# A change to a kernel

A Trainium2 kernel in raw Bass. Each change is traced through the code before it is run; then its result is given, and at the end why.

## The inputs

The reference program's inputs, by name, type and shape:

~~~text
x: float32 [8, 64, 256, 256]
L0_conv_weight_real: float32 [64, 64, 32, 32]
L0_conv_weight_imag: float32 [64, 64, 32, 32]
L1_conv_weight: float32 [64, 16, 3, 3]
L1_conv_bias: float32 [64]
L2_conv_kernel: float32 [7, 7]
L3_conv_w_in: float32 [384, 64]
L3_conv_w_dw: float32 [384, 1, 3, 3]
L3_conv_fft_filter: float32 [384, 1, 1, 8, 5]
L3_conv_w_out: float32 [64, 192]
~~~

## The kernel

This version passes the check below. Parts that the changes do not touch are left out, as marked.

~~~python
import numpy as np
import concourse.bass as bass
from concourse import mybir
from contextlib import ExitStack
FP32 = mybir.dt.float32
ALU = mybir.AluOpType
ACT = mybir.ActivationFunctionType
C, H, W = 64, 256, 256
P = 128
GROUPS = 32
MODES = 32
EPS = 1e-5
BANK = 512
CT = 8
# ... lines 15 to 23 left out
    def sbuf(self, name, shape):
        return self.stack.enter_context(self.nc.sbuf_tensor(f"{self.name}_{name}", shape, FP32))
    def psum(self, name, shape):
        return self.stack.enter_context(self.nc.psum_tensor(f"{self.name}_{name}", shape, FP32))
    def sem(self, name):
        return self.stack.enter_context(self.nc.semaphore(f"{self.name}_{name}"))
# ... lines 30 to 54 left out
        step = s.sem("step")
# ... lines 56 to 128 left out
def spectral_forward(nc, x, consts, moments, modes_in, B):
    K2 = 2 * MODES
    NX = 4
# ... lines 132 to 156 left out
            def load(b, t):
                for half in range(2):
                    src = x[b, t * CT:(t + 1) * CT, half * P:(half + 1) * P, :].rearrange("c h w -> h c w")
                    sp.dma_start(x_tile[t % NX][:, half, :, :], src).then_inc(x_loaded[t % NX], 16)
# ... lines 161 to 235 left out
def spectral_mix(nc, w_real, w_imag, stats_dram, modes_in, modes_out, B):
    MC = 4 * MODES
    NCH = MODES * MODES // MC
    MB = BANK // C
    NB = MC // MB
    with Stage(nc, "mix") as s:
        norm = s.sbuf("norm", [P, B, 2])
        scale = s.sbuf("scale", [P, 2, B])
# ... lines 244 to 250 left out
        step = s.sem("step")
# ... lines 252 to 348 left out
        y_stored = [s.sem(f"y_stored{i}") for i in range(4)]
# ... lines 350 to 362 left out
        def rows_of(t, b, i, dram):
            return dram[b * 2 + i, t * CT:(t + 1) * CT, :, :].rearrange("c (f h) w -> f h c w", f=2)
# ... lines 365 to 497 left out
DILATIONS = (1, 6, 12, 18)
GROUP = C // len(DILATIONS)
SLOTS = P // GROUP
RUN = SLOTS - 2
# ... lines 502 to 513 left out
    for i, (_, last) in enumerate(dilated_rows(d)):
        last = min(last, RUN)
# ... lines 516 to 527 left out
def dilated_conv(nc, x, y, taps_dram, bias_dram, stats_dram, slot_masks, moments, B):
    NG = len(DILATIONS)
    NX = 3
    PAIR = BANK // W
# ... lines 532 to 567 left out
    with Stage(nc, "dil") as s:
        raw = [s.sbuf(f"raw{i}", [P, LARGEST, W]) for i in range(NX)]
        normed = [s.sbuf(f"normed{i}", [P, LARGEST, W + 2 * MARGIN]) for i in range(NX)]
        taps = s.sbuf("taps", [P, NG, 3, P])
        bias = s.sbuf("bias", [P, NG])
# ... lines 573 to 577 left out
        ps = [s.psum(f"ps{i}", [P, PAIR, W]) for i in range(8)]
# ... lines 579 to 618 left out
            def load(b, c):
                for src, dst in transfers(x, b, c, loads):
                    sp.dma_start(dst, src).then_inc(loaded[c % NX], 16)
            def store(b, c):
                for dst, src in transfers(y, b, c, stores):
                    sp.dma_start(dst, src).then_inc(stored[c % NX], 16)
# ... lines 625 to 627 left out
            def image(b, first, last):
                for c in range(NC):
                    sp.wait_ge(out_ready, b * NC + c + 1)
                    store(b, c)
                    if c + AHEAD < NC or not last:
                        if c > 0:
                            sp.wait_ge(stored[(c - 1) % NX], finished(stores, b, c - 1))
                        elif not first:
                            sp.wait_ge(stored[NX - 1], finished(stores, b - 1, NC - 1))
                        if c + AHEAD < NC:
                            load(b, c + AHEAD)
                        else:
                            load(b + 1, c + AHEAD - NC)
# ... lines 641 to 653 left out
        def _(act):
            act.wait_ge(kinds_ready, 1)
            with act.Fori(0, B) as b:
                for c, (g, c0, c1) in enumerate(chunks):
# ... lines 658 to 662 left out
                    while j < c1:
# ... lines 664 to 667 left out
                        last = nc.scalar.activation(normed[i][:, j - c0:end - c0, MARGIN:MARGIN + W],
                                                    raw[i][:, j - c0:end - c0, :], ACT.Identity,
                                                    scale=scale[:, 0:1], bias=scale[:, 1:2])
# ... lines 671 to 694 left out
        def _(dve):
# ... lines 696 to 707 left out
            with dve.Fori(0, B) as b:
                m = 0
                for c, (g, c0, c1) in enumerate(chunks):
                    for _, j0, j1 in items[c]:
                        dve.wait_ge(item_done, b * NI + m + 1 + NI)
                        here = raw[c % NX][:, j0 - c0:j1 - c0, :]
# ... lines 714 to 731 left out
def dilated_constants():
    slot = np.arange(P) // GROUP
    pair = np.arange(P) % GROUP // 2
    first, last = np.meshgrid(np.arange(SLOTS), np.arange(SLOTS), indexing="ij")
# ... lines 736 to 738 left out
        for part, (j0, j1, last) in enumerate(dilated_parts(d)):
# ... lines 740 to 745 left out
def depthwise_mish(nc, x, y, consts, kernel_all, kernel_halo, stats_dram, moments, B):
    NS, NU = 4, 4
    UC = CT // 2
    HALO = (0, 32)
    with Stage(nc, "dw") as s:
# ... lines 751 to 753 left out
        edge = [s.sbuf(f"edge{i}", [P, CT, W]) for i in range(2)]
# ... lines 755 to 767 left out
        ps = [s.psum(f"ps{i}", [P, UC, W]) for i in range(NU)]
# ... lines 769 to 771 left out
        step = s.sem("step")
        x_loaded = [s.sem(f"x_loaded{i}") for i in range(NS)]
        y_stored = [s.sem(f"y_stored{i}") for i in range(NS)]
# ... lines 775 to 777 left out
        conv_done = s.sem("conv_done")
# ... lines 779 to 784 left out
        chain = s.sem("chain")
        unit_free = s.sem("unit_free")
        y_ready = s.sem("y_ready")
# ... lines 788 to 795 left out
        def rows_of(dram, b, t):
            return dram[b, t * CT:(t + 1) * CT, :, :].rearrange("c (f h) w -> f h c w", f=2)
# ... lines 798 to 805 left out
        def _(sp):
# ... lines 807 to 809 left out
            def load(b, t, first=False):
                n = t % NS
                if not first:
                    sp.wait_ge(y_stored[n], b * (32 * NT // NS) + 32 * (t // NS))
                for half in range(2):
                    sp.dma_start(x_tile[n][:, half, :, :], rows_of(x, b, t)[half]).then_inc(x_loaded[n], 16)
                sp.dma_start(norm[n][:, :, :], stats_dram[b, t * CT:(t + 1) * CT, :].partition_broadcast(P)
                             ).then_inc(x_loaded[n], 16)
# ... lines 818 to 820 left out
            def image(b, first, last):
                for t in range(NT):
                    sp.wait_ge(y_ready, b * NT + t + 1)
                    for half in range(2):
                        sp.dma_start(rows_of(y, b, t)[half], x_tile[t % NS][:, half, :, :]
                                     ).then_inc(y_stored[t % NS], 16)
                    nt = t + AHEAD
                    if nt < NT:
                        load(b, nt, first and nt < NS)
                    elif not last:
                        load(b + 1, nt - NT)
# ... lines 832 to 853 left out
        def _(act):
# ... lines 855 to 867 left out
            def image(b, first, last):
                for t in range(NT):
                    for u in range(NU):
                        at = b * (NT * NU) + t * NU + u
                        i = u % 2
                        act.wait_ge(cap_ready, at + 1)
                        nc.scalar.activation(power[i][:, :, :], capped[i][:, :, :], ACT.Exp).then_inc(exp_ready, 1)
                        act.wait_ge(denom_ready, at + 1)
                        nc.scalar.activation(recip[i][:, :, :], denom[i][:, :, :], ACT.Ln).then_inc(log_ready, 1)
                        act.wait_ge(log_ready, at + 1)
                        nc.scalar.activation(recip[i][:, :, :], recip[i][:, :, :], ACT.Exp, scale=-1.0
                                             ).then_inc(recip_ready, 1)
                        if u == 0 and t < NT - 1:
                            normalise(b, t + 1)
                        elif u == 0 and not last:
                            normalise(b + 1, 0)
# ... lines 884 to 908 left out
        def _(dve):
            done = [0]
            def chained(instruction):
                done[0] += 1
                instruction.then_inc(step, 1)
                dve.wait_ge(step, done[0])
# ... lines 915 to 934 left out
            nc.vector.sem_inc(unit_free, NU)
            mo = moments[:, :, :].rearrange("p (b g) k -> p b g k", b=B)
            with dve.Fori(0, B) as b:
                for t in range(NT):
# ... lines 939 to 942 left out
                    def cap(u):
                        at, _, _, i = place_of(u)
                        dve.wait_ge(conv_done, at + 1)
                        nc.vector.tensor_scalar(capped[i][:, :, :], ps[u][:, :, :], 20.0, None, ALU.min
                                                ).then_inc(cap_ready, 1)
                    def fraction(u):
# ... lines 949 to 951 left out
                        nc.vector.scalar_tensor_tensor(top, e, 2.0, e, ALU.add, ALU.mult).then_inc(numer_ready, 1)
                        dve.wait_ge(numer_ready, at + 1)
                        nc.vector.tensor_scalar(denom[i][:, :, :], top, 2.0, None, ALU.add).then_inc(denom_ready, 1)
                        nc.vector.tensor_tensor(top, ps[u][:, :, :], top, ALU.mult).then_inc(unit_free, 1)
                    def finish(u):
                        at, part, half, i = place_of(u)
                        c0 = part * UC
                        here = x_tile[n][:, half, c0:c0 + UC, :]
                        down, top, r = denom[i][:, :, :], numer[i][:, :, :], recip[i][:, :, :]
                        dve.wait_ge(recip_ready, at + 1)
                        nc.vector.tensor_tensor(down, down, r, ALU.mult).then_inc(chain, 1)
                        dve.wait_ge(chain, at * CH + 1)
                        nc.vector.scalar_tensor_tensor(down, down, 2.0, r, ALU.subtract, ALU.mult).then_inc(chain, 1)
                        dve.wait_ge(chain, at * CH + 2)
                        dve.wait_ge(unit_free, at + 1 + NU)
                        nc.vector.tensor_tensor(top, top, down, ALU.mult).then_inc(chain, 1)
                        dve.wait_ge(chain, at * CH + 3)
                        nc.vector.tensor_tensor(here, here, top, ALU.subtract).then_inc(summed, 1)
# ... lines 970 to 980 left out
                    last.then_inc(y_ready, 1)
                    dve.wait_ge(y_ready, b * NT + t + 1)
                    nc.vector.sem_inc(may_aggregate, 1)
# ... lines 984 to 992 left out
    for kw in range(KS):
# ... lines 994 to 998 left out
def mish_kernels(kernel):
    turned = kernel[::-1, ::-1]
    k_all = np.broadcast_to(turned.reshape(1, KS * KS), (P, KS * KS))
    k_halo = np.zeros((P, KS), kernel.dtype)
    for first in (0, 32):
        k_halo[first:first + KR * KS] = np.repeat(turned.T, KR, axis=0)
    return np.ascontiguousarray(k_all), k_halo
PATCH = 8
CIN = 384
def patch_filter_block(nc, x, y, consts, w_in, w_dw, filt, w_out, stats_dram, B):
    S = H // PATCH
    NB = 4
    HW_ = W // 2
# ... lines 1012 to 1028 stand in the diff
        ident32 = s.sbuf("ident32", [P, 32])
        to_freq = s.sbuf("to_freq", [P, PX])
        to_pixel = s.sbuf("to_pixel", [P, PX])
# ... lines 1032 to 1039 stand in the diff
        ps_y = s.psum("ps_y", [P, 2, BANK])
        ps_conv = s.psum("ps_conv", [P, 4, 2, W])
        consts_loaded = s.sem("consts_loaded")
# ... lines 1043 to 1097 stand in the diff
            v = dram[b].rearrange("c (q r) (k f w) -> q f c r k w", r=PATCH, k=2, f=2)
            return v[q, f]
        def rows_of(dram, b, q, parity):
            v = dram[b].rearrange("c (q r e) w -> q e c r w", e=2, r=PATCH // 2)
            return v[q, parity]
        def patches(i, k, ct, p):
            half = grid[i][:, ct, 1:PATCH + 1, 1 + k * HW_:1 + (k + 1) * HW_]
            return half.rearrange("p r (j a c) -> p a j r c", a=2, c=PATCH)[:, p]
        @block.sync
        def _(sp):
# ... lines 1108 to 1111 left out
            for f in range(2):
                hp = slice(f * C, (f + 1) * C)
                small += [(norm[hp, :, :], stats_dram.rearrange("b c k -> c b k")), (w_in_s[hp, :], w_in)]
            for dst, src in small:
                sp.dma_start(dst, src).then_inc(consts_loaded, 16)
            assert len(small) == NCONSTS
            sp.wait_ge(setup_ready, SETUPS)
            def load_in(b, q, i):
                v = x_in[i % NX]
# ... lines 1121 to 1138 stand in the diff
            def step(b, q, i, last):
# ... lines 1140 to 1158 stand in the diff
                    for i in range(NB):
                        step(b, j * NB + i, i, last)
                for q in range(S - tail, S):
                    step(b, q, q % NB, last)
            if B > 1:
# ... lines 1164 to 1171 stand in the diff
                nc.gpsimd.memset(grid[i][:, :, :, 0:1], 0.0)
                nc.gpsimd.memset(grid[i][:, :, :, W + 1:W + 2], 0.0)
            nc.gpsimd.memset(zero[:, :, :], 0.0).then_inc(setup_ready, 1)
        @block.tensor
        def _(pe):
# ... lines 1177 to 1180 left out
            def go():
                nc.tensor.sem_inc(may_start, 1)
            def turn():
# ... lines 1184 to 1189 left out
                last.then_inc(turned_done, 1)
            def transform():
                for k in range(2):
                    for j in range(NJ):
                        at = (k * NJ + j) * PX
                        for p in range(2):
                            for f in range(2):
# ... lines 1197 to 1199 left out
                                if k == 1 and j == NJ - 1:
                                    last.then_inc(spectrum_done, 1)
            def project(ps, k, j):
                for f in range(2):
                    nc.tensor.matmul(ps[:, f, 0:CIN],
                                     spectrum[f * C:(f + 1) * C, k, j, :, :].rearrange("p a b -> p (a b)"),
                                     w_in_s[f * C:(f + 1) * C, :], start=True, stop=True).then_inc(wide_done, 1)
            def invert(ps, k, ct):
                for f in range(2):
                    for j in range(NJ):
                        at = (f * NJ + j) * PX
                        for p in range(2):
                            for h in range(2):
# ... lines 1213 to 1216 left out
                                if f == 1 and j == NJ - 1:
                                    last.then_inc(grid_done, 1)
            def taps(i, ct):
                for t in range(TAPS):
                    kh, kw = divmod(t, 3)
                    for j in range(4):
                        for g in range(4):
                            gp, jp = slice(32 * g, 32 * g + 32), slice(32 * j, 32 * j + 32)
                            last = nc.tensor.matmul(ps_conv[jp, g, :, :], diag[gp, ct, t, :],
                                                    grid[i][gp, ct, 2 * j + kh:2 * j + kh + 2, kw:kw + W],
# ... lines 1227 to 1243 stand in the diff
                    n = number(made)
# ... lines 1245 to 1251 stand in the diff
                if made:
                    pe.wait_ge(wide_scaled, n * 2 + 1)
# ... lines 1254 to 1327 stand in the diff
        @block.scalar
        def _(act):
            act.wait_ge(consts_loaded, 16 * NCONSTS)
            act.wait_ge(setup_ready, SETUPS)
            def normalise(strip):
                b, q, i = strip
                m = number(strip)
                act.wait_ge(in_loaded[i % NX], 16 * S * b + q // NX * 32 + 32)
                if not (isinstance(m, int) and m == 0):
                    act.wait_ge(turned_done, m)
                nc.scalar.sem_inc(may_start, 1)
# ... lines 1339 to 1341 left out
                                     ).then_inc(normed_ready, 1)
            def turn_copy(strip):
                m = number(strip)
                act.wait_ge(turned_done, m + 1)
# ... lines 1346 to 1380 stand in the diff
                none = zero[:, :, :].broadcast_to([P, CTS, W])
                if edge(strip, 0):
                    last = nc.scalar.activation(rows(i, 0), none, ACT.Copy)
                else:
                    nc.scalar.activation(rows(i, 0), rows(before, PATCH), ACT.Copy)
                    last = nc.scalar.activation(rows(before, PATCH + 1), rows(i, 1), ACT.Copy)
                if edge(strip, S - 1):
# ... lines 1388 to 1403 stand in the diff
                    grid_copy(made, ps_x, 0, 0)
                    grid_copy(made, ps_y, 0, 1)
# ... lines 1406 to 1418 stand in the diff
                    grid_copy(made, ps_y, 1, 0)
                    grid_copy(made, ps_x, 1, 1)
                    grid_copy(made, ps_y, 1, 2)
                    halo_copies(made)
                if begun:
                    for j in range(NJ):
                        wide_copy(begun, ps_y if j % 2 else ps_x, 0, j)
            steps(act, step)
# ... lines 1427 to 1433 stand in the diff
            last.then_inc(setup_ready, 1)
# ... lines 1435 to 1529 stand in the diff
    r, c = np.meshgrid(np.arange(n), np.arange(n), indexing="ij")
    basis, spread = [], []
    for kx, ky in [(kx, ky) for ky in range(n // 2 + 1) for kx in range(n)]:
        own = ky in (0, n // 2)
# ... lines 1534 to 1537 left out
        gain = np.zeros((n, n // 2 + 1))
# ... lines 1539 to 1548 left out
def channel_order():
    h = CIN // 2
    return np.concatenate([np.r_[C * t:C * (t + 1), h + C * t:h + C * (t + 1)] for t in range(CIN // P)])
def projection_layouts(w_in, w_dw, filt, w_out):
    order = channel_order()
# ... lines 1554 to 1560 stand in the diff
        return nc.dram_tensor(name, shape, FP32, kind="Internal").ap()
    shape = [B, C, H, W]
    x1, x2, x3 = (scratch(f"x{i}", shape) for i in (1, 2, 3))
    stats = [scratch(f"norm{i}", [B, C, 2]) for i in range(4)]
# ... lines 1565 to 1585 left out
def kernel(x, L0_conv_weight_real, L0_conv_weight_imag, L1_conv_weight, L1_conv_bias, L2_conv_kernel,
# ... lines 1587 to 1589 left out
    B = x.shape[0]
    consts = {**constants(), **dilated_constants(), **mish_constants(), **patch_constants()}
    kernel_all, kernel_halo = mish_kernels(np.asarray(L2_conv_kernel))
    w_in, w_dw, filt, w_out = projection_layouts(*map(np.asarray, (L3_conv_w_in, L3_conv_w_dw, L3_conv_fft_filter,
# ... lines 1594 to 1609 left out
    build(nc, B, consts=const_aps, y=y, **ins)
    r = run_bass_kernel_spmd(nc, [{**arrays, **tables}], core_ids=[0])
    return r.results[0]["out_y"]
~~~

## The check

Each version is built for the chip and then run in the instruction-level simulator with its race detector on. The run must end, and the outputs must be finite and agree with the reference within bounds. A version can fail by a data race, a semaphore race, a deadlock, NaN or inf, wrong values, a read of memory that it has not written, or a refusal by the build. The simulator fills memory that was never written with NaN and refuses most reads of bytes that still belong to an earlier tile.

## Change 1, to the kernel above

~~~diff
--- before.py
+++ after.py
@@ -1012,17 +1012,22 @@
     PX = PATCH * PATCH
     NJ = 4
     CTS = CIN // P
+    PTS = CTS - 1
     TAPS = 9
+    CHAIN = TAPS - 1
+    HR = PATCH // 2
     NX = 2
     with Stage(nc, "l3") as s:
         x_in = [s.sbuf(f"x_in{i}", [P, PATCH, HW_]) for i in range(NX)]
-        x_res = [s.sbuf(f"x_res{i}", [P, PATCH // 2, W]) for i in range(NX)]
+        x_res = s.sbuf("x_res", [P, PATCH // 2, W])
         normed = s.sbuf("normed", [P, 2 * NJ * 2, PATCH, PATCH])
         grid = [s.sbuf(f"grid{i}", [P, CTS, PATCH + 2, W + 2]) for i in range(NB)]
         turned = s.sbuf("turned", [P, 2, NJ, P])
         spectrum = s.sbuf("spectrum", [P, 2, NJ, 2, PX])
         wide = [s.sbuf(f"wide{k}", [P, 2, NJ, CIN]) for k in range(2)]
-        gated = [s.sbuf(f"gated{t}", [P, 2, 2, W]) for t in range(CTS)]
+        gated = [[s.sbuf(f"gated{i}{t}", [P, 2, 2, W]) for t in range(PTS)] for i in range(2)]
+        acc = [s.sbuf(f"acc{h}", [P, HR, W]) for h in range(2)]
+        product = s.sbuf("product", [P, HR, W])
         norm = s.sbuf("norm", [P, B, 2])
         zero = s.sbuf("zero", [P, 1, 1])
         ident = s.sbuf("ident", [P, P])
@@ -1032,8 +1037,8 @@
         gain = s.sbuf("gain", [P, CIN])
         w_in_s = s.sbuf("w_in", [P, CIN])
         w_dw_s = s.sbuf("w_dw", [P, CTS, TAPS])
-        diag = s.sbuf("diag", [P, CTS, TAPS, 32])
-        w_out_s = s.sbuf("w_out", [P, 2 * CTS, C])
+        diag = s.sbuf("diag", [P, PTS, TAPS, 32])
+        w_out_s = s.sbuf("w_out", [P, 2 * PTS + 1, C])
         spread = x_in[0][0:40, 0, 0:P]
         filt_s = x_in[1][0:40, 0:3, :]
         ps_x = s.psum("ps_x", [P, 2, BANK])
@@ -1043,55 +1048,63 @@
         gain_done = s.sem("gain_done")
         setup_ready = s.sem("setup_ready")
         in_loaded = [s.sem(f"in_loaded{i}") for i in range(NX)]
-        res_loaded = [s.sem(f"res_loaded{i}") for i in range(NX)]
-        y_stored = [s.sem(f"y_stored{i}") for i in range(NX)]
+        res_loaded = s.sem("res_loaded")
+        y_stored = s.sem("y_stored")
         normed_ready = s.sem("normed_ready")
         may_start = s.sem("may_start")
         turned_done = s.sem("turned_done")
-        turned_act = s.sem("turned_act")
-        turned_dve = s.sem("turned_dve")
+        turned_ready = s.sem("turned_ready")
         spectrum_done = s.sem("spectrum_done")
-        spectrum_act = s.sem("spectrum_act")
-        spectrum_dve = s.sem("spectrum_dve")
+        spectrum_ready = s.sem("spectrum_ready")
         wide_done = s.sem("wide_done")
-        wide_act = s.sem("wide_act")
-        wide_dve = s.sem("wide_dve")
+        wide_ready = s.sem("wide_ready")
         wide_scaled = s.sem("wide_scaled")
         grid_done = s.sem("grid_done")
-        grid_act = s.sem("grid_act")
-        grid_dve = s.sem("grid_dve")
+        grid_ready = s.sem("grid_ready")
         halo_ready = s.sem("halo_ready")
         conv_done = s.sem("conv_done")
         gelu_ready = s.sem("gelu_ready")
         gate_ready = s.sem("gate_ready")
+        base_ready = s.sem("base_ready")
+        chain = s.sem("chain")
+        side_ready = s.sem("side_ready")
+        product_ready = s.sem("product_ready")
         out_done = s.sem("out_done")
         y_ready = s.sem("y_ready")
         block = s.block()
         WIDES, WIDE_TILES, GRIDS, GRID_TILES, SPECTRUM_TILES = 2 * NJ, 2, 2 * CTS, 4, 4
-        CONV_TILES, OUT_TILES, GELUS = 16, 8, 2 * CTS
+        CONV_TILES, OUT_TILES, GELUS = 16, 4, 2 * PTS
         NCONSTS, SETUPS = 12, 3
         def number(strip):
             return strip[0] * S + strip[1]
         def steps(eng, step):
-            step(None, None, (0, 0, 0))
-            step(None, (0, 0, 0), (0, 1, 1))
-            step(None, (0, 1, 1), (0, 2, 2))
-            def image(b, last):
+            step(None, None, None, (0, 0, 0))
+            step(None, None, (0, 0, 0), (0, 1, 1))
+            step(None, None, (0, 1, 1), (0, 2, 2))
+            def image(b, first, last):
                 def ahead(q, i, lead):
                     if isinstance(q, int) and q + lead >= S:
                         return None if last else (b + 1, q + lead - S, (i + lead) % NB)
                     return b, q + lead, (i + lead) % NB
-                with eng.Fori(0, S // NB - 1) as j:
+                def strip(q, i):
+                    before = None if first and isinstance(q, int) and q == 0 else (b, q - 1, (i - 1) % NB)
+                    step(before, (b, q, i), ahead(q, i, 2), ahead(q, i, 3))
+                if first:
                     for i in range(NB):
-                        q = j * NB + i
-                        step((b, q, i), ahead(q, i, 2), ahead(q, i, 3))
+                        strip(i, i)
+                with eng.Fori(1 if first else 0, S // NB - 1) as j:
+                    for i in range(NB):
+                        strip(j * NB + i, i)
                 for i in range(NB):
-                    q = S - NB + i
-                    step((b, q, i), ahead(q, i, 2), ahead(q, i, 3))
+                    strip(S - NB + i, i)
+                if last:
+                    step((b, S - 1, NB - 1), None, None, None)
+            image(0, True, B == 1)
+            if B > 2:
+                with eng.Fori(1, B - 1) as b:
+                    image(b, False, False)
             if B > 1:
-                with eng.Fori(0, B - 1) as b:
-                    image(b, False)
-            image(B - 1, True)
+                image(B - 1, False, True)
         def edge(strip, value):
             return isinstance(strip[1], int) and strip[1] == value
         def half_of(dram, b, q, f):
@@ -1121,18 +1134,15 @@
                 for f in range(2):
                     sp.dma_start(v[f * C:(f + 1) * C, :, :].rearrange("p r (k w) -> p r k w", k=2),
                                  half_of(x, b, q, f)).then_inc(in_loaded[i % NX], 16)
-            def load_res(b, q, i):
+            def load_res(b, q):
                 for e in range(2):
-                    sp.dma_start(x_res[i % NX][e * C:(e + 1) * C, :, :], rows_of(x, b, q, e)
-                                 ).then_inc(res_loaded[i % NX], 16)
-            def store(b, q, i):
+                    sp.dma_start(x_res[e * C:(e + 1) * C, :, :], rows_of(x, b, q, e)).then_inc(res_loaded, 16)
+            def store(b, q):
                 for e in range(2):
-                    sp.dma_start(rows_of(y, b, q, e), x_res[i % NX][e * C:(e + 1) * C, :, :]
-                                 ).then_inc(y_stored[i % NX], 16)
+                    sp.dma_start(rows_of(y, b, q, e), x_res[e * C:(e + 1) * C, :, :]).then_inc(y_stored, 16)
             for q in range(NX):
                 load_in(0, q, q)
-            for q in range(NX):
-                load_res(0, q, q)
+            load_res(0, 0)
             for q in range(NX, 5):
                 sp.wait_ge(normed_ready, q - NX + 1)
                 load_in(0, q, q)
@@ -1140,19 +1150,19 @@
                 n = b * S + q
                 def ahead(lead, load):
                     if not isinstance(q, int) or q + lead < S:
-                        load(b, q + lead, i + lead)
+                        load(b, q + lead)
                     elif not last:
-                        load(b + 1, q + lead - S, i + lead)
-                def next_in(*strip):
+                        load(b + 1, q + lead - S)
+                def next_in(b, q):
                     sp.wait_ge(normed_ready, n + 4)
-                    load_in(*strip)
-                def next_res(*strip):
-                    sp.wait_ge(y_stored[i % NX], 16 * b * S + q // NX * 32 + 32)
-                    load_res(*strip)
+                    load_in(b, q, i + 5)
+                def next_res(b, q):
+                    sp.wait_ge(y_stored, 32 * n + 32)
+                    load_res(b, q)
                 ahead(5, next_in)
                 sp.wait_ge(y_ready, n + 1)
-                store(b, q, i)
-                ahead(NX, next_res)
+                store(b, q)
+                ahead(1, next_res)
             def image(b, last):
                 tail = 2 * NB
                 with sp.Fori(0, (S - tail) // NB) as j:
@@ -1164,8 +1174,7 @@
                 with sp.Fori(0, B - 1) as b:
                     image(b, False)
             image(B - 1, True)
-            for i in range(NX):
-                sp.wait_ge(y_stored[i], 32 * (B * S // NX))
+            sp.wait_ge(y_stored, 32 * B * S)
         @block.gpsimd
         def _(pool):
             for i in range(NB):
@@ -1227,17 +1236,22 @@
                                                     start=(t == 0), stop=(t == TAPS - 1))
                             if t == TAPS - 1:
                                 last.then_inc(conv_done, 1)
-            def output():
-                for a in range(2 * CTS):
+            def output(i):
+                for a in range(2 * PTS):
                     for e in range(2):
                         for j in range(4):
                             jp = slice(32 * j, 32 * j + 32)
-                            last = nc.tensor.matmul(ps_conv[e * C:(e + 1) * C, j, 0, :], w_out_s[jp, a, :],
-                                                    gated[a // 2][jp, a % 2, e, :],
-                                                    start=(a == 0), stop=(a == 2 * CTS - 1))
-                            if a == 2 * CTS - 1:
+                            nc.tensor.matmul(ps_conv[e * C:(e + 1) * C, j, 0, :], w_out_s[jp, a, :],
+                                             gated[i % 2][a // 2][jp, a % 2, e, :], start=(a == 0), stop=False)
+                for r in range(2):
+                    for h in range(2):
+                        for e in range(2):
+                            hp = slice(h * C, (h + 1) * C)
+                            last = nc.tensor.matmul(ps_conv[e * C:(e + 1) * C, 2 * h + r, 0, :], w_out_s[hp, 2 * PTS, :],
+                                                    product[hp, 2 * r + e, :], start=False, stop=True)
+                            if r == 1:
                                 last.then_inc(out_done, 1)
-            def step(conv, made, begun):
+            def step(ended, conv, made, begun):
                 if conv:
                     q, ci = number(conv), conv[2]
                 if made:
@@ -1245,7 +1259,8 @@
                 if begun:
                     m = number(begun)
                 if conv:
-                    pe.wait_ge(y_ready, q)
+                    if not (isinstance(q, int) and q < 2):
+                        pe.wait_ge(y_ready, q - 1)
                     pe.wait_ge(halo_ready, q + (1 if edge(conv, S - 1) else 2))
                     go()
                     taps(ci, 0)
@@ -1254,74 +1269,62 @@
                     go()
                     invert(ps_x, 0, 0)
                     invert(ps_y, 0, 1)
-                    pe.wait_ge(grid_act, n * GRIDS + 1)
-                    pe.wait_ge(grid_dve, n * GRIDS + 1)
+                    pe.wait_ge(grid_ready, n * GRIDS + 1)
                     go()
                     invert(ps_x, 0, 2)
                 if begun:
                     pe.wait_ge(normed_ready, m + 1)
                     if made:
-                        pe.wait_ge(grid_act, n * GRIDS + 2)
-                        pe.wait_ge(grid_dve, n * GRIDS + 2)
+                        pe.wait_ge(grid_ready, n * GRIDS + 2)
                     go()
                     turn()
+                if made:
+                    pe.wait_ge(grid_ready, n * GRIDS + 3)
+                    go()
+                    project(ps_x, 1, 0)
+                    if begun:
+                        pe.wait_ge(turned_ready, m + 1)
+                        go()
+                    project(ps_y, 1, 1)
+                    for j in range(2, NJ):
+                        pe.wait_ge(wide_ready, n * WIDES + NJ + j - 1)
+                        go()
+                        project(ps_y if j % 2 else ps_x, 1, j)
                 if conv:
-                    pe.wait_ge(gate_ready, q * CTS + 1)
+                    pe.wait_ge(gate_ready, q * PTS + 1)
                     go()
                     taps(ci, 1)
                 if made:
-                    pe.wait_ge(grid_act, n * GRIDS + 3)
-                    pe.wait_ge(grid_dve, n * GRIDS + 3)
-                    go()
-                    project(ps_x, 1, 0)
-                    if begun:
-                        pe.wait_ge(turned_act, m + 1)
-                        pe.wait_ge(turned_dve, m + 1)
-                        go()
-                    project(ps_y, 1, 1)
-                    for j in range(2, NJ):
-                        pe.wait_ge(wide_act, n * WIDES + NJ + j - 1)
-                        pe.wait_ge(wide_dve, n * WIDES + NJ + j - 1)
-                        go()
-                        project(ps_y if j % 2 else ps_x, 1, j)
-                if conv:
-                    pe.wait_ge(gate_ready, q * CTS + 2)
-                    go()
-                    taps(ci, 2)
-                if made:
                     pe.wait_ge(wide_scaled, n * 2 + 2)
                 if begun:
-                    pe.wait_ge(turned_act, m + 1)
-                    pe.wait_ge(turned_dve, m + 1)
+                    pe.wait_ge(turned_ready, m + 1)
                     go()
                     transform()
                 if made:
                     go()
                     invert(ps_y, 1, 0)
                     if begun:
-                        pe.wait_ge(spectrum_act, m + 1)
-                        pe.wait_ge(spectrum_dve, m + 1)
+                        pe.wait_ge(spectrum_ready, m + 1)
                         go()
                     invert(ps_x, 1, 1)
-                    pe.wait_ge(grid_act, n * GRIDS + 4)
-                    pe.wait_ge(grid_dve, n * GRIDS + 4)
+                    pe.wait_ge(grid_ready, n * GRIDS + 4)
                     go()
                     invert(ps_y, 1, 2)
-                if conv:
-                    pe.wait_ge(gate_ready, q * CTS + 3)
+                if ended:
+                    a = number(ended)
+                    if conv:
+                        pe.wait_ge(gate_ready, q * PTS + 2)
+                    pe.wait_ge(product_ready, 2 * a + 2)
                     go()
-                    output()
+                    output(ended[2])
                 if begun:
                     for j in range(NJ):
                         if j >= 2:
-                            pe.wait_ge(wide_act, m * WIDES + j - 1)
-                            pe.wait_ge(wide_dve, m * WIDES + j - 1)
+                            pe.wait_ge(wide_ready, m * WIDES + j - 1)
                         elif made:
-                            pe.wait_ge(grid_act, n * GRIDS + 5 + j)
-                            pe.wait_ge(grid_dve, n * GRIDS + 5 + j)
+                            pe.wait_ge(grid_ready, n * GRIDS + 5 + j)
                         else:
-                            pe.wait_ge(spectrum_act, m + 1)
-                            pe.wait_ge(spectrum_dve, m + 1)
+                            pe.wait_ge(spectrum_ready, m + 1)
                         go()
                         project(ps_y if j % 2 else ps_x, 0, j)
             steps(pe, step)
@@ -1346,35 +1349,38 @@
                 if not (isinstance(m, int) and m == 0):
                     act.wait_ge(spectrum_done, m * SPECTRUM_TILES)
                 nc.scalar.sem_inc(may_start, 1)
-                nc.scalar.activation(turned[:, 0, :, :], ps_y[:, 0, :].rearrange("p (j c) -> p j c", j=NJ), ACT.Copy
-                                     ).then_inc(turned_act, 1)
+                nc.scalar.activation(turned[:, :, :, :], ps_y[:, :, :].rearrange("p k (j c) -> p k j c", j=NJ), ACT.Copy
+                                     ).then_inc(turned_ready, 1)
             def spectrum_copy(strip):
                 m = number(strip)
                 act.wait_ge(spectrum_done, (m + 1) * SPECTRUM_TILES)
                 if not (isinstance(m, int) and m == 0):
                     act.wait_ge(wide_done, m * (WIDES * WIDE_TILES))
                 nc.scalar.sem_inc(may_start, 1)
-                nc.scalar.activation(spectrum[:, :, :, 0, :],
-                                     ps_x[:, 0, :].rearrange("p (k j b) -> p k j b", k=2, j=NJ), ACT.Copy
-                                     ).then_inc(spectrum_act, 1)
+                nc.scalar.activation(spectrum[:, :, :, :, :].rearrange("p k j a b -> p a (k j) b"),
+                                     ps_x[:, :, :].rearrange("p a (j b) -> p a j b", b=PX), ACT.Copy
+                                     ).then_inc(spectrum_ready, 1)
             def wide_copy(strip, ps, k, j):
                 n = number(strip)
                 act.wait_ge(wide_done, (n * WIDES + k * NJ + j + 1) * WIDE_TILES)
                 if j == 0 and not (isinstance(n, int) and n == 0):
                     act.wait_ge(grid_done, ((n - 1) * GRIDS + (k + 1) * CTS) * GRID_TILES)
                 nc.scalar.sem_inc(may_start, 1)
-                nc.scalar.activation(wide[k][:, 0, j, :], ps[:, 0, 0:CIN], ACT.Copy).then_inc(wide_act, 1)
+                nc.scalar.activation(wide[k][:, :, j, :], ps[:, :, 0:CIN], ACT.Copy).then_inc(wide_ready, 1)
             def grid_copy(strip, ps, k, ct):
                 n, i = number(strip), strip[2]
+                if k + ct == 0 and not (isinstance(n, int) and n < NB):
+                    act.wait_ge(chain, (n - NB + 1) * (2 * CHAIN))
                 act.wait_ge(grid_done, (n * GRIDS + k * CTS + ct + 1) * GRID_TILES)
                 nc.scalar.sem_inc(may_start, 1)
-                nc.scalar.activation(patches(i, k, ct, 0), ps[:, 0, :].rearrange("p (j r c) -> p j r c", r=PATCH, c=PATCH),
-                                     ACT.Copy).then_inc(grid_act, 1)
+                for p in range(2):
+                    last = nc.scalar.activation(patches(i, k, ct, p),
+                                                ps[:, p, :].rearrange("p (j r c) -> p j r c", r=PATCH, c=PATCH), ACT.Copy)
+                last.then_inc(grid_ready, 1)
             def halo_copies(strip):
                 n, i = number(strip), strip[2]
                 before = (i - 1) % NB
-                act.wait_ge(grid_act, (n + 1) * GRIDS)
-                act.wait_ge(grid_dve, (n + 1) * GRIDS)
+                act.wait_ge(grid_ready, (n + 1) * GRIDS)
                 nc.scalar.sem_inc(may_start, 1)
                 def rows(g, r):
                     return grid[g][:, :, r, 1:W + 1]
@@ -1388,16 +1394,40 @@
                     last = nc.scalar.activation(rows(i, PATCH + 1), none, ACT.Copy)
                 last.then_inc(halo_ready, 1)
             def gelu(strip, ct):
-                q = number(strip)
-                if not (isinstance(q, int) and q == 0):
-                    act.wait_ge(out_done, q * OUT_TILES)
-                act.wait_ge(conv_done, (q * CTS + ct + 1) * CONV_TILES)
+                q, i = number(strip), strip[2]
+                if not (isinstance(q, int) and q < 2):
+                    act.wait_ge(out_done, (q - 1) * OUT_TILES)
+                act.wait_ge(conv_done, (q * PTS + ct + 1) * CONV_TILES)
                 nc.scalar.sem_inc(may_start, 1)
                 for a in range(2):
-                    nc.scalar.activation(gated[ct][:, a, :, :], ps_conv[:, a, :, :], ACT.Gelu).then_inc(gelu_ready, 1)
-            def step(conv, made, begun):
+                    nc.scalar.activation(gated[i % 2][ct][:, a, :, :], ps_conv[:, a, :, :], ACT.Gelu
+                                         ).then_inc(gelu_ready, 1)
+            def base(strip, h):
+                a, i = number(strip), strip[2]
+                kh, kw = divmod(TAPS - 1, 3)
+                if not (isinstance(a, int) and a == 0):
+                    act.wait_ge(product_ready, 2 * a + h - 1)
+                act.wait_ge(halo_ready, a + (1 if edge(strip, S - 1) else 2))
+                nc.scalar.sem_inc(may_start, 1)
+                nc.scalar.activation(acc[h][:, :, :], grid[i][:, PTS, h * HR + kh:h * HR + kh + HR, kw:kw + W], ACT.Identity,
+                                     scale=w_dw_s[:, PTS, TAPS - 1:TAPS], bias=zero[:, 0, :]).then_inc(base_ready, 1)
+            def side_gelu(strip, h):
+                a = number(strip)
+                if h == 0 and not (isinstance(a, int) and a == 0):
+                    act.wait_ge(out_done, a * OUT_TILES)
+                act.wait_ge(chain, (2 * a + h + 1) * CHAIN)
+                nc.scalar.sem_inc(may_start, 1)
+                if h == 0:
+                    nc.scalar.activation(acc[0][0:C, :, :], acc[0][0:C, :, :], ACT.Gelu)
+                    last = nc.scalar.activation(product[0:C, :, :], acc[0][C:P, :, :], ACT.Copy)
+                else:
+                    last = nc.scalar.activation(product[C:P, :, :], acc[1][0:C, :, :], ACT.Gelu)
+                last.then_inc(side_ready, 1)
+            def step(ended, conv, made, begun):
                 if begun:
                     normalise(begun)
+                if ended:
+                    base(ended, 1)
                 if conv:
                     gelu(conv, 0)
                 if made:
@@ -1406,13 +1436,15 @@
                     grid_copy(made, ps_x, 0, 2)
                 if begun:
                     turn_copy(begun)
-                if conv:
-                    gelu(conv, 1)
                 if made:
                     for j in range(NJ):
                         wide_copy(made, ps_y if j % 2 else ps_x, 1, j)
+                if ended:
+                    side_gelu(ended, 0)
+                    side_gelu(ended, 1)
                 if conv:
-                    gelu(conv, 2)
+                    base(conv, 0)
+                    gelu(conv, 1)
                 if begun:
                     spectrum_copy(begun)
                 if made:
@@ -1427,7 +1459,7 @@
         @block.vector
         def _(dve):
             dve.wait_ge(consts_loaded, 16 * NCONSTS)
-            for ct in range(CTS):
+            for ct in range(PTS):
                 for t in range(TAPS):
                     last = nc.vector.tensor_scalar(diag[:, ct, t, :], ident32[:, :], w_dw_s[:, ct, t:t + 1], None,
                                                    ALU.mult)
@@ -1435,95 +1467,70 @@
             dve.wait_ge(gain_done, 1)
             nc.vector.tensor_copy(gain[:, :], ps_x[:, 0, 0:CIN]).then_inc(setup_ready, 1)
             dve.wait_ge(setup_ready, SETUPS)
-            def turn_copy(strip):
-                m = number(strip)
-                dve.wait_ge(turned_done, m + 1)
-                if not (isinstance(m, int) and m == 0):
-                    dve.wait_ge(spectrum_done, m * SPECTRUM_TILES)
+            def scale(strip, k):
+                n = number(strip)
+                dve.wait_ge(wide_ready, n * WIDES + (k + 1) * NJ)
+                for f in range(2):
+                    last = nc.vector.tensor_tensor(wide[k][:, f, :, :], wide[k][:, f, :, :],
+                                                   gain[:, :].unsqueeze(1).broadcast_to([P, NJ, CIN]), ALU.mult)
+                last.then_inc(wide_scaled, 1)
+            def gate(strip, ct):
+                q, i = number(strip), strip[2]
+                for a in range(2):
+                    here = gated[i % 2][ct][:, a, :, :]
+                    dve.wait_ge(gelu_ready, q * GELUS + 2 * ct + a + 1)
+                    last = nc.vector.tensor_tensor(here, here, ps_conv[:, 2 + a, :, :], ALU.mult)
+                last.then_inc(gate_ready, 1)
+            def tap(strip, h, t):
+                a, i = number(strip), strip[2]
+                kh, kw = divmod(t, 3)
+                if t == 0:
+                    dve.wait_ge(base_ready, 2 * a + h + 1)
+                else:
+                    dve.wait_ge(chain, (2 * a + h) * CHAIN + t)
+                nc.vector.scalar_tensor_tensor(acc[h][:, :, :], grid[i][:, PTS, h * HR + kh:h * HR + kh + HR, kw:kw + W],
+                                               w_dw_s[:, PTS, t:t + 1], acc[h][:, :, :], ALU.mult, ALU.add
+                                               ).then_inc(chain, 1)
+            def multiply(strip, h):
+                a = number(strip)
+                hp = slice(h * C, (h + 1) * C)
+                dve.wait_ge(side_ready, 2 * a + h + 1)
+                nc.vector.tensor_tensor(product[hp, :, :], product[hp, :, :], acc[h][hp, :, :], ALU.mult
+                                        ).then_inc(product_ready, 1)
+            def add_x(strip):
+                n = number(strip)
+                dve.wait_ge(res_loaded, 32 * n + 32)
+                dve.wait_ge(out_done, (n + 1) * OUT_TILES)
                 nc.vector.sem_inc(may_start, 1)
-                nc.vector.tensor_copy(turned[:, 1, :, :], ps_y[:, 1, :].rearrange("p (j c) -> p j c", j=NJ)
-                                      ).then_inc(turned_dve, 1)
-            def spectrum_copy(strip):
-                m = number(strip)
-                dve.wait_ge(spectrum_done, (m + 1) * SPECTRUM_TILES)
-                if not (isinstance(m, int) and m == 0):
-                    dve.wait_ge(wide_done, m * (WIDES * WIDE_TILES))
-                nc.vector.sem_inc(may_start, 1)
-                nc.vector.tensor_copy(spectrum[:, :, :, 1, :],
-                                      ps_x[:, 1, :].rearrange("p (k j b) -> p k j b", k=2, j=NJ)
-                                      ).then_inc(spectrum_dve, 1)
-            def wide_scale(strip, ps, k, j):
-                n = number(strip)
-                dve.wait_ge(wide_done, (n * WIDES + k * NJ + j + 1) * WIDE_TILES)
-                if j == 0 and not (isinstance(n, int) and n == 0):
-                    dve.wait_ge(grid_done, ((n - 1) * GRIDS + (k + 1) * CTS) * GRID_TILES)
-                nc.vector.sem_inc(may_start, 1)
-                nc.vector.tensor_tensor(wide[k][:, 1, j, :], ps[:, 1, 0:CIN], gain[:, :], ALU.mult
-                                        ).then_inc(wide_dve, 1)
-            def scale_copied(strip, k):
-                n = number(strip)
-                dve.wait_ge(wide_act, n * WIDES + (k + 1) * NJ)
-                dve.wait_ge(wide_dve, n * WIDES + (k + 1) * NJ)
-                nc.vector.sem_inc(may_start, 1)
-                nc.vector.tensor_tensor(wide[k][:, 0, :, :], wide[k][:, 0, :, :],
-                                        gain[:, :].unsqueeze(1).broadcast_to([P, NJ, CIN]), ALU.mult
-                                        ).then_inc(wide_scaled, 1)
-            def grid_copy(strip, ps, k, ct):
-                n, i = number(strip), strip[2]
-                dve.wait_ge(grid_done, (n * GRIDS + k * CTS + ct + 1) * GRID_TILES)
-                nc.vector.sem_inc(may_start, 1)
-                nc.vector.tensor_copy(patches(i, k, ct, 1), ps[:, 1, :].rearrange("p (j r c) -> p j r c", r=PATCH, c=PATCH)
-                                      ).then_inc(grid_dve, 1)
-            def gate(strip, ct, a):
-                q = number(strip)
-                dve.wait_ge(gelu_ready, q * GELUS + 2 * ct + a + 1)
-                last = nc.vector.tensor_tensor(gated[ct][:, a, :, :], gated[ct][:, a, :, :],
-                                               ps_conv[:, 2 + a, :, :], ALU.mult)
-                if a == 1:
-                    last.then_inc(gate_ready, 1)
-            def add_x(strip):
-                b, q, i = strip
-                dve.wait_ge(res_loaded[i % NX], 16 * S * b + q // NX * 32 + 32)
-                dve.wait_ge(out_done, (number(strip) + 1) * OUT_TILES)
-                nc.vector.sem_inc(may_start, 1)
-                nc.vector.tensor_tensor(x_res[i % NX][:, :, :], ps_conv[:, :, 0, :], x_res[i % NX][:, :, :], ALU.add
+                nc.vector.tensor_tensor(x_res[:, :, :], ps_conv[:, :, 0, :], x_res[:, :, :], ALU.add
                                         ).then_inc(y_ready, 1)
-            def step(conv, made, begun):
+            def step(ended, conv, made, begun):
+                if made:
+                    scale(made, 0)
+                if ended:
+                    for t in range(5, CHAIN):
+                        tap(ended, 0, t)
+                    for t in range(0, 2):
+                        tap(ended, 1, t)
                 if conv:
-                    gate(conv, 0, 0)
+                    gate(conv, 0)
+                if ended:
+                    for t in range(2, 7):
+                        tap(ended, 1, t)
                 if made:
-                    grid_copy(made, ps_x, 0, 0)
+                    scale(made, 1)
+                if ended:
+                    tap(ended, 1, 7)
+                    multiply(ended, 0)
+                    multiply(ended, 1)
                 if conv:
-                    gate(conv, 0, 1)
-                if made:
-                    grid_copy(made, ps_y, 0, 1)
-                    grid_copy(made, ps_x, 0, 2)
-                if begun:
-                    turn_copy(begun)
-                for j in range(NJ):
-                    if made:
-                        wide_scale(made, ps_y if j % 2 else ps_x, 1, j)
-                    if conv and j < 2:
-                        gate(conv, 1, j)
-                if made:
-                    scale_copied(made, 1)
+                    gate(conv, 1)
+                    for t in range(0, 4):
+                        tap(conv, 0, t)
+                if ended:
+                    add_x(ended)
                 if conv:
-                    gate(conv, 2, 0)
-                if begun:
-                    spectrum_copy(begun)
-                if conv:
-                    gate(conv, 2, 1)
-                if made:
-                    grid_copy(made, ps_y, 1, 0)
-                    grid_copy(made, ps_x, 1, 1)
-                    grid_copy(made, ps_y, 1, 2)
-                for j in range(NJ):
-                    if begun:
-                        wide_scale(begun, ps_y if j % 2 else ps_x, 0, j)
-                    if conv and j == 1:
-                        add_x(conv)
-                if begun:
-                    scale_copied(begun, 0)
+                    tap(conv, 0, 4)
             steps(dve, step)
 def patch_constants():
     n = PATCH
@@ -1554,7 +1561,8 @@
     w_in = np.ascontiguousarray(w_in[order].T)
     w_dw = np.ascontiguousarray(w_dw.reshape(CIN, 9)[order].reshape(CIN // P, P, 9).transpose(1, 0, 2))
     filt = np.ascontiguousarray(filt.reshape(CIN, 40)[order].T)
-    w_out = np.tile(w_out.T.reshape(CIN // 64, 32, C).transpose(1, 0, 2), (4, 1, 1))
+    first = np.tile(w_out.T[0:P].reshape(4, 32, C).transpose(1, 0, 2), (4, 1, 1))
+    w_out = np.concatenate([first, np.tile(w_out.T[P:CIN // 2], (2, 1))[:, None, :]], 1)
     return w_in, w_dw, filt, np.ascontiguousarray(w_out)
 def build(nc, B, x, w_real, w_imag, dil_taps, dil_bias, kernel_all, kernel_halo, w_in, w_dw, filt, w_out, consts, y):
     def scratch(name, shape):
~~~

### Trace

1. Hunks in order.
- Constants and buffers: `PTS=2`, `CHAIN=8`, `HR=4`; one `x_res`; `gated` 2×2; new `acc`, `product`; smaller `diag`, `w_out_s`.
- Semaphores: the act/dve pairs become single `turned_ready`, `spectrum_ready`, `wide_ready`, `grid_ready`. New are `base_ready`, `chain`, `side_ready`, `product_ready`; `OUT_TILES=4`, `GELUS=4`.
- `steps`: a fourth stage `ended`, peeled first trips, an extra final step.
- SP: one residual slot.
- PE: `output` delayed by one strip; `taps` only for ct 0 and 1; a K=64 tail from `product`; new waits.
- ACT: all per-strip copies out of PSUM, plus `base` and `side_gelu`.
- DVE: `scale`, `gate`, `tap`, `multiply`, `add_x`.
- Host: `w_out` layout.

2. Does it fit? Bytes per partition: x_in 8192, x_res 4096, normed 4096, grid 4·3·10·258·4 = 123840, turned 4096, spectrum 4096, wide 24576, gated 16384, acc 8192, product 4096: 201664. Small ones: ident 512, ident32 128, to_freq and to_pixel 512, gain 1536, w_in 1536, w_dw 108, diag 2304, w_out 1280, zero 4: 7920. The sum is 209584 plus 8·B, against about 212,800 usable. It fits for a modest B. PSUM stays at ps_x 2, ps_y 2, ps_conv 4 banks.

3. Is the arithmetic of the side path right? `acc[h]` holds rows 4h to 4h+3 of grid slice 2. `base` applies tap 8 and DVE adds taps 0 to 7. For h=0, gelu works in place on partitions 0:64 and `product[0:C]` receives `acc[0][C:P]`; for h=1 `product[C:P]` is gelu of `acc[1][0:C]`. `multiply` pairs each with its other half, both inputs starting at the same partition. The tail writes bank 2h+r from row 2r+e, that is row 4h+2r+e = 2j+e, the same meaning as `gated[..][jp, a%2, e]`. The `start=False` tail follows a==0 starts in the same bank and quadrants. Values agree.

4. Counts. `out_done`: r==1 gives h×e = 4 increments, matching `OUT_TILES`. `gate_ready` gives 2 per strip, `gelu_ready` 4, `chain` 16, `base_ready`, `side_ready` and `product_ready` 2 each. `x_res`: `y_stored >= 32n+32` before the reload of the next strip, and `res_loaded >= 32n+32` before `add_x`; only one strip is in flight per semaphore value.

5. Could the stage deadlock? `base(ended,1)` for a needs `product_ready >= 2a`, from the previous step's `multiply(a-1,1)`. `side_gelu(ended,0)` needs chain (2a+1)·8; DVE reaches taps 5 to 7 after `scale(made,0)`, whose `wide_ready` came in the step before. `side_gelu(ended,1)` needs tap (1,7), after `scale(made,1)`, whose copies ACT issues before `side_gelu`. `gate(conv,1)` comes after the multiplies, and ACT's `gelu(conv,1)` after side_gelu. PE's `output` waits on both and nothing earlier depends on it. No cycle appears.

6. Reuse of grid slots: `grid_copy` for n>=4 waits `chain >= (n-3)*16`, all DVE taps of strip n-4, which ended one step earlier. The slice-2 reads by `base` are covered through the same chain. `gated[i % 2]` is rewritten after `out_done >= (q-1)*4`, so `output(q-2)` is done. `product` waits `out_done >= 4a`. Closed.

7. Reuse of ps_conv. The old code had `pe.wait_ge(y_ready, q)` before `taps(ci, 0)`. The new code has `if not (isinstance(q, int) and q < 2): pe.wait_ge(y_ready, q - 1)`. Take q=2: `y_ready >= 1` means `add_x(0)` finished, in the step with conv=1. DVE issues `gate(conv=1, 1)` before that `add_x`, and moreover `output(0)` waited `gate_ready >= 1*2+2`. Strip 1's reads of ps_conv are thus ordered before `taps` of strip 2. A middle trip q=7 goes the same way.

8. Take q=1. `steps` runs `strip(0,0)` with `before = None`, so `ended` is None in the step conv=0, made=2, begun=3. There PE runs `taps(0,0)`, waits `gate_ready >= 1`, runs `taps(0,1)`. The wait `gate_ready >= q*PTS+2` sits inside `if ended:` and is skipped. In the next step q=1 is a Python int, so the `y_ready` wait is skipped too. Only `halo_ready >= 3` stands before `taps(1, 0)`, which overwrites ps_conv banks 0 to 3.

9. Does `halo_ready >= 3` carry DVE's `gate(0, 1)`? That gate reads `ps_conv[:, 2 + a, :, :]` after `gelu_ready` 3 and 4. Halo 3 comes from ACT's `halo_copies` of strip 2, after `gelu(0,1)`, `spectrum_copy(3)` and the grid copies of strip 2. Those ACT instructions wait on `conv_done`, `spectrum_done`, `wide_done`, `grid_done` and `grid_ready`, which come from PE and ACT. The `chain` wait is skipped for n=2 < NB; `base(0,0)` skips `product_ready` because a=0. ACT's own reads are therefore ordered, the DVE reads are not.

10. Could a DVE semaphore reach PE another way? In step conv=0 PE waits `wide_scaled >= 5` and `>= 6`, from `scale(2,0)` and `scale(2,1)`. DVE issues `scale(made, 1)` before `gate(conv, 1)`, so these say nothing of the later gate. The next `wide_scaled` wait, 7, stands after `taps(1,0)`, as does `gate_ready >= 3`. `go()` only increments `may_start`. The left-out parts of `turn` and `transform` belong to this step; `turn` runs before `taps(0,1)`, so it cannot wait for the second gate.

11. Consequence: PE's write of ps_conv banks 2 and 3 for strip 1 and DVE's read of them for strip 0 ct 1 have no edge between them. The Trainium skill's PSUM page says the hardware does not arbitrate TensorE writes against VectorE reads in one bank and quadrant, and asks for a semaphore guard by bank. In time the gate will likely run first, since several ACT copies lie between, but that is a delay and not an order.

12. Weighing: space, operands, counts and the chain of waits close. What remains is the pipeline's fill: the delayed `output` used to carry the gate's completion to PE, and on the first strip there is no `ended`. A race detector following semaphores should report the ps_conv write by `taps(1,0)` against the read by `gate(0,1)`. The doubt is whether a detector working from actual overlap would miss it. A data race is forecast.

Verdict before the run: it fails with a data race (chance of passing: 18 in 100).

### Result

The version failed with a data race.

~~~text
PsumBankConflict: PSUM bank conflict (core 0): PE WRITE(l3_ps_conv) and the earlier DVE READ(l3_ps_conv) both use PSUM bank 6, partitions 0-31, and nothing orders them: the earlier instruction is DVE instruction #6962 and engine PE is only synchronized with DVE instructions through #6961.
Prior Instruction I-33287 : DVE TensorTensor wait:S[l3_gelu_ready]>=3 out=[dt.float32@l3_gated01_set:[[1024, 128], [1, 512]]] in=[dt.float32@l3_gated01_set:[[1024, 128], [1, 512]], dt.float32@l3_ps_conv_set+1024:[[2048, 128], [1, 512]]] op=AluOpType.mult 
Current Instruction I-12135 :  PE Matmult out=[dt.float32@l3_ps_conv_set+1024:[[2048, 32], [1, 512]]] in=[dt.float32@l3_grid1_set+495360:[[7740, 32], [258, 2], [1, 256]], dt.float32@l3_diag_set+36864:[[576, 32], [1, 32]]] start_tensor_calc=True stop_tensor_calc=False tile_size=(32, 32) tile_position=(64, 0) 
~~~

## Trying a fix

Steps 8 to 11 found it: the read of bank 6 at `ps_conv` offset 1024 is `gate(0,1)` with `a=0`, behind `gelu_ready` 3; the PE write comes from `taps(1,0)` on `grid1`. The repair must supply `gate_ready >= PTS` there, for q=1 alone, since `y_ready` covers later strips.

~~~diff
--- before.py
+++ after.py
@@ -1262,4 +1262,6 @@
                     if not (isinstance(q, int) and q < 2):
                         pe.wait_ge(y_ready, q - 1)
+                    if isinstance(q, int) and q == 1:
+                        pe.wait_ge(gate_ready, PTS)
                     pe.wait_ge(halo_ready, q + (1 if edge(conv, S - 1) else 2))
                     go()
~~~

`gate_ready >= 2` is reached by the second gate of strip 0, which includes both of its reads in DVE order, so banks 6 and 7 are free before `taps(1,0)`. That gate needs only ACT and PE work of the step before, so no cycle arises. No count or space changes. Later strips keep `y_ready`, and the final `output` follows `product_ready`. The remaining risk is a second fault in the new side path that the first one hid. Chance of passing: 83 in 100.

The patched version passed the check.

The run confirms that the two added lines clear the reported conflict and that the side path passes in the simulator; the patched version was not run on a chip. They cure the fault with the missing order alone and keep the delayed `output`. The forecast's "needs only ACT and PE work" is false: `gate(0, 1)` also stands behind DVE's `scale(made, 1)`, and `taps(0, 1)` behind `gate_ready >= 1`. Neither closes a cycle.

## Why change 1 failed

The PSUM page of the Trainium skill decides: a TensorE write and a VectorE read of one bank and quadrant must be ordered by a semaphore, since the hardware does not arbitrate. The passing kernel had `pe.wait_ge(gate_ready, q * CTS + 3)` before `output()` in the same step, and `pe.wait_ge(y_ready, q)` before the next strip's `taps(ci, 0)`. The change delays `output` by one strip and skips the `y_ready` wait for `q < 2`, so `taps(1, 0)` has neither order behind it. A chip would be harmed whenever the two accesses overlap, or the write comes before the read.

The trace in hindsight. The forecast was right. Step 8 decided it, with steps 9 and 10. Step 10 leaned partly on left-out lines of `turn` and `transform`; the message settles that, since PE is synchronized only through the instruction just before the gate. Step 12's doubt, that a detector working from actual overlap might miss the race when the gate likely runs first (step 11), is settled too: the gate was the earlier access and was still reported. The pass of the patched version supports the fit of step 2, the values of step 3 and the waits of steps 4 to 7, as far as the build and the simulator test them.

To carry over. When a stage is moved one trip later in a software pipeline, list the waits it made on behalf of other stages, and trace the fill trips where that stage is absent and guards such as `q < 2` drop the substitute wait.
